# A change to a kernel

A Trainium2 kernel in Tile for eight cores. Each change is traced through the code before it is run; then its result is given, and at the end why.

## The inputs

From the reference program:

~~~python
kernel_name = 'mk_adj_preln_d1_adj_r2_a31870'
_drawn_inputs = setup_float32
def setup_float32(seed: int=0):
    np.random.seed(seed)
    _w = jnp.asarray
    def _rec_inputs():
        import jax
        import jax.numpy as jnp
        _gk = jax.random.key(0)
        x = -0.001547 + 1.001 * jax.random.normal(jax.random.fold_in(_gk, 1), (1354, 64), jnp.float32)
        _w = (1.0 + jnp.arange(1354, dtype=jnp.float32)) ** (-0.5)
        _w = _w / _w.mean()
        _pij = jnp.clip(0.0118168 * _w[:, None] * _w[None, :], 0.0, 1.0)
        _a = jax.random.uniform(jax.random.fold_in(_gk, 2), (1354, 1354)) < _pij
        _a = jnp.logical_or(_a, jnp.eye(1354, dtype=bool))
        _af = _a.astype(jnp.float32)
        _af = _af * jax.random.uniform(jax.random.fold_in(_gk, 3), (1354, 1354), jnp.float32, 0.05, 1)
        adj = _af
        return (x, adj)
    x, adj = _rec_inputs()
    def _L0_gnn_setup():
        import jax, jax.numpy as jnp
        import numpy as np
        def _laplacian(A):
            d = jnp.sum(A, axis=-1)
            dinv = 1.0 / jnp.sqrt(d)
            return A * dinv[:, None] * dinv[None, :]
        def _poly(A, theta):
            t = jax.nn.sigmoid(theta)
            N = A.shape[-1]
            P = jnp.eye(N, dtype=A.dtype)
            seg = P
            for i in range(theta.shape[0]):
                seg = seg @ A
                P = P + seg * t[i]
            return P
        key = jax.random.key(0)
        k1, k2, k3, k4 = jax.random.split(key, 4)
        N, DIN, DOUT, K_CHEB = (2048, 64, 64, 2)
        return {'x': jax.random.normal(k1, (N, DIN), dtype=jnp.float32), 'A': jax.random.uniform(k2, (N, N), dtype=jnp.float32), 'theta': jax.random.normal(k3, (K_CHEB,), dtype=jnp.float32), 'W': jax.random.normal(k4, (DOUT, DIN), dtype=jnp.float32) / np.float32(np.sqrt(DIN)), 'b': jnp.zeros((DOUT,), dtype=jnp.float32), 'k': 4}
    _L0_gnn_all = _L0_gnn_setup()
    _L0_gnn_in = {k: v for k, v in _L0_gnn_all.items() if k in ('theta', 'W', 'b')}
    del _L0_gnn_all
    return {'x': x, 'adj': adj, 'L0_gnn_theta': _L0_gnn_in['theta'], 'L0_gnn_W': _L0_gnn_in['W'], 'L0_gnn_b': _L0_gnn_in['b']}
def setup_float32(seed=0):
    import zlib
    import numpy as np
    out = dict(_drawn_inputs(seed))
    spreads = {'L0_gnn_b': (0.0, 0.1)}
    factors = {'L0_gnn_theta': 64.0}
    for name, (base, spread) in spreads.items():
        noise = np.random.default_rng([zlib.crc32(name.encode()), seed]).standard_normal(out[name].shape)
        drawn = base * np.exp(spread * noise) if base else spread * noise
        out[name] = jnp.asarray(drawn.astype(out[name].dtype))
    for name, factor in factors.items():
        out[name] = (out[name] * factor).astype(out[name].dtype)
    return out
def setup_inputs():
    return {k: jnp.asarray(v).astype(jnp.bfloat16) for k, v in setup_float32(0).items()}
~~~

## The kernel

This version passes the check below.

~~~python
import numpy as np
import ml_dtypes
import concourse.bass as bass
from concourse import mybir
F32 = mybir.dt.float32
BF = mybir.dt.bfloat16
AL = mybir.AluOpType
AF = mybir.ActivationFunctionType
AX = mybir.AxisListType
N = 1354
NT = 11
B2 = 1018
KP = [128] * 8 + [112] * 3
BC = [512, 512, 330]
SWD = [256, 256, 224]
def input_shard_spec():
    return {}
def kernel(tc, ins, outs):
    nc = tc.nc
    x, A, theta, W, b = (ins[k] for k in ("x", "adj", "L0_gnn_theta", "L0_gnn_W", "L0_gnn_b"))
    out = outs[0]
    bf = ml_dtypes.bfloat16
    ident_tab = nc.inline_tensor(np.eye(128, dtype=np.float32).astype(bf), name="ident_tab")
    e2 = np.zeros((42, 98 + 336), np.float32)
    for i in range(42):
        e2[i, 98 + 112 * (i // 14) + i % 14] = 1.0
    e2_tab = nc.inline_tensor(e2.astype(bf), name="e2_tab")
    with tc.sbuf_pool(name="sb", bufs=1) as sb, tc.psum_pool(name="ps", bufs=1) as ps, tc.manual_schedule():
        def T(shape, dt, name):
            return sb.tile(shape, dt, name=name)
        def bank(name, tag, dt=F32):
            return ps.tile([128, 512 if dt == F32 else 1024], dt, name=name, tag=tag)
        pid = nc.sync.partition_id()
        Ac1 = T([128, N], BF, "Ac1")
        T2f = T([128, N], BF, "T2f")
        At = [T([128, NT, BC[i]], BF, f"At{i}") for i in range(3)]
        IB = T([128, 128], BF, "IB")
        E2 = T([42, 336], BF, "E2")
        SW = T([106, 106], F32, "SW")
        th = T([128, 2], BF, "th")
        t = T([128, 2], F32, "t")
        bb = T([128, 64], BF, "bb")
        Wn = T([64, 64], BF, "Wn")
        xo = T([128, 2, 64], BF, "xo")
        zl = T([128, 128], BF, "zl")
        zr = T([128, 512], BF, "zr")
        KD = T([128, NT], F32, "KD")
        V2 = T([128, NT], BF, "V2")
        Q2 = T([128, 3, 2], BF, "Q2")
        QA = T([128, 2, 8], BF, "QA")
        I2 = T([128, 64], BF, "I2")
        qb2 = T([106, 736], F32, "qb2")
        g = T([128, NT, 64], BF, "g")
        YG1 = T([128, 8, 64], BF, "YG1")
        YG2 = T([112, 3, 64], BF, "YG2")
        own_d = T([128, 2], F32, "own_d")
        d1h = T([128, 2], F32, "d1h")
        eps = T([128, 1], F32, "eps")
        dum = T([128, 1], F32, "dum")
        jnk = T([128, N], BF, "jnk")
        jnk2 = T([42, N], BF, "jnk2")
        qb = T([128, N], F32, "qb")
        Z1 = T([128, N], F32, "Z1")
        Z2 = T([106, 736], F32, "Z2")
        def own1(src, c0, c1, i=None):
            i = pid if i is None else i
            return src[0:1024, c0:c1].rearrange("(p c) d -> p c d", c=8)[:, bass.ds(i, 1), :].rearrange(
                "p c d -> p (c d)")
        def own2(src, c0, c1, i=None):
            i = pid if i is None else i
            v = src[B2:N, c0:c1].rearrange("(t c p) d -> t c p d", t=3, c=8)
            return v[:, bass.ds(i, 1), :, :].rearrange("t c p d -> t (c p) d")
        def ktile(ap, s):
            if s < 8:
                return ap[:, 0:1024].rearrange("p (a c) -> p c a", c=8)[:, s, :]
            return ap[:, B2 + 112 * (s - 8):B2 + 112 * (s - 7)]
        hist = []
        def dma(depth, out_, in_, eng=None):
            i = (eng or nc.sync).dma_start(out=out_, in_=in_)
            if depth and len(hist) >= depth:
                tc.add_manual_dep(i.ins, hist[-depth].ins.name, mybir.DependencyInfo(
                    mybir.DependencyClass.Sync, mybir.DependencyReason.DATA), reason="pace loads")
            hist.append(i)
        def load(depth, s0, s1, i, eng=None):
            p = KP[s0]
            c0, c1 = 512 * i, 512 * i + BC[i]
            if s0 < 8:
                src = A[0:1024, c0:c1].rearrange("(a c) d -> a c d", c=8)[:, s0:s1, :]
            else:
                r = B2 + 112 * (s0 - 8)
                src = A[r:r + 112 * (s1 - s0), c0:c1].rearrange("(s a) d -> a s d", a=112)
            dma(depth, At[i][0:p, s0:s1, :], src, eng)
        nc.vector.memset(T2f[32:64, :], 0.0)
        nc.vector.memset(own_d[:], 1.0)
        nc.gpsimd.memset(zl[:], 0.0)
        nc.gpsimd.memset(zr[:], 0.0)
        nc.gpsimd.memset(KD[:, 8:NT], 1.0)
        nc.gpsimd.memset(eps[:], 1e-5)
        nc.gpsimd.memset(dum[:], 1.0)
        pidv = nc.vector.partition_id()
        pidg = nc.gpsimd.partition_id()
        nc.gpsimd.dma_start(out=xo[:, 0, :], in_=own1(x, 0, 64, pidg))
        nc.gpsimd.dma_start(out=xo[0:42, 1, :], in_=own2(x, 0, 64, pidg))
        nc.gpsimd.dma_start(out=Wn[:], in_=W[:, :])
        with tc.collective(replica_groups=[list(range(8))], sems=6,
                           shared_outs=[KD[:], V2[:], Q2[:], QA[:], g[:], YG1[:], YG2[:]]) as cc:
            sem = cc.sems
            def gather(i, o1, o2, K1, K2, K):
                i1 = cc.remote_dma_broadcast_einops(K1, o1, remote_sem=sem[i], repeat="R p f -> S p R f")
                i2 = cc.remote_dma_broadcast_einops(K2, o2, remote_sem=sem[i],
                                                    repeat="R (t p) f -> S (R p) t f", sizes={"p": 14})
                cc.wait_inc(sem[i], i1 + i2, acquire=[K[:]])
            dma(0, th[:], theta[:].unsqueeze(0).broadcast_to([128, 2]), nc.scalar)
            dma(0, IB[:], ident_tab[:, :], nc.scalar)
            load(0, 0, 1, 0, nc.scalar)
            dma(0, T2f[0:42, :], own2(A, 0, N))
            dma(0, Ac1[:, 0:1024], own1(A, 0, 1024))
            dma(0, Ac1[:, 1024:N], own1(A, 1024, N))
            load(0, 1, 2, 0)
            dma(0, T2f[64:106, 0:1020], own2(A, 4, 1024))
            for s in range(2, NT):
                load(6, s, s + 1, 0)
                if s == 6:
                    dma(6, T2f[64:106, B2:1242], own2(A, 1130, N))
            for s in range(NT):
                load(6, s, s + 1, 1)
            for s0, s1 in ((0, 2), (2, 4), (4, 6), (6, 8), (8, 10), (10, 11)):
                load(5, s0, s1, 2)
            U1 = [bank(f"U1_{i}", f"u1_{i}") for i in range(3)]
            U2 = [bank(f"U2_{i}", f"u2_{i}") for i in range(3)]
            for u, w in ((U1[0], 512), (U2[0], 256), (U1[1], 512), (U2[1], 256), (U2[2], 256), (U1[2], 512)):
                nc.tensor.matmul(u[:, 0:w], zl[:], zr[:, 0:w], start=True, stop=True, skip_group_check=True)
            def warm(n):
                for _ in range(n):
                    nc.tensor.matmul(U1[2][:], zl[:], zr[:], start=True, stop=True, skip_group_check=True)
            nc.scalar.activation(t[:], th[:], AF.Sigmoid)
            nc.scalar.sqrt(dum[:], dum[:])
            AT = T([128, NT, 170], BF, "AT")
            pA = bank("pA0", "A", BF)
            pB = bank("pB0", "B", BF)
            def rowsum(j, src, acc):
                nc.vector.tensor_scalar(out=j, in0=src, scalar1=1.0, scalar2=0.0, op0=AL.mult, op1=AL.add,
                                        accum_out=acc)
            stt = T([128, 2, 6], F32, "stt")
            mv = T([128, 2, 2], F32, "mv")
            rs = T([128, 2], F32, "rs")
            hh = T([128, 2, 64], BF, "hh")
            hT = T([64, 170], BF, "hT")
            WT = T([64, 64], BF, "WT")
            go = T([128, 2, 64], BF, "go")
            xb = T([128, 2, 64], F32, "xb")
            PO = [128, 42]
            rowsum(jnk2[:], T2f[0:42, :], own_d[0:42, 1:2])
            rowsum(jnk[:, 0:1024], Ac1[:, 0:1024], d1h[:, 0:1])
            rowsum(jnk[:, 1024:N], Ac1[:, 1024:N], d1h[:, 1:2])
            nc.vector.tensor_add(own_d[:, 0:1], d1h[:, 0:1], d1h[:, 1:2])
            gather(0, own_d[:, 0:1], own_d[0:42, 1:2], KD[:, 0:8].unsqueeze(2), KD[0:112, 8:NT].unsqueeze(2), KD)
            for s in range(NT):
                nc.tensor.transpose(pB[0:KP[s], s * 42:(s + 1) * 42], ktile(T2f[0:42, :], s), IB[0:42, 0:42])
            for s in range(8):
                nc.tensor.transpose(pA[:, s * 128:(s + 1) * 128], ktile(Ac1[:], s), IB[:])
            for s in range(8, NT):
                nc.tensor.transpose(pB[0:112, 462 + (s - 8) * 128:462 + (s - 7) * 128], ktile(Ac1[:], s), IB[:])
            def pre1(i):
                nc.scalar.activation(U1[i][:, 0:BC[i]], Ac1[:, 512 * i:512 * i + BC[i]], AF.Identity, scale=t[:, 0:1])
            def pre2(i):
                if i < 2:
                    nc.scalar.activation(
                        U2[i][0:106, 0:256].rearrange("p (a c) -> p a c", c=4),
                        T2f[0:106, 512 * i:512 * i + 512].rearrange("p (a c) -> p a c", c=8)[:, :, 0:4],
                        AF.Identity, scale=t[0:106, 0:1])
                else:
                    nc.scalar.activation(U2[i][0:106, 0:224], T2f[0:106, B2:1242], AF.Identity, scale=t[0:106, 0:1])
            pre1(0)
            nc.scalar.copy(AT[:, 0:4, 42:170], pA[:, 0:512].rearrange("p (s c) -> p s c", c=128))
            nc.scalar.copy(AT[:, 4:8, 42:170], pA[:, 512:1024].rearrange("p (s c) -> p s c", c=128))
            pre2(0)
            nc.vector.tensor_copy(AT[:, 0:8, 0:42], pB[:, 0:336].rearrange("p (s c) -> p s c", c=42))
            nc.vector.tensor_copy(AT[0:112, 8:NT, 0:42], pB[0:112, 336:462].rearrange("p (s c) -> p s c", c=42))
            nc.vector.tensor_copy(AT[0:112, 8:NT, 42:170], pB[0:112, 462:846].rearrange("p (s c) -> p s c", c=128))
            nc.gpsimd.memset(AT[0:6, 8, :], 0.0)
            def diag(i):
                lo, hi = 64 * i, 64 * i + 64
                v = U1[i][:].rearrange("p (a c) -> p a c", c=8)[lo:hi, :, bass.ds(pidv, 1)].rearrange(
                    "p a c -> p (a c)")
                nc.vector.scalar_tensor_tensor(out=v, in0=IB[lo:hi, lo:hi], scalar=own_d[lo:hi, 0:1], in1=v,
                                               op0=AL.mult, op1=AL.add)
            diag(0)
            nc.gpsimd.tensor_copy(I2[0:64, :], IB[0:64, 0:64])
            nc.gpsimd.tensor_copy(I2[64:128, :], IB[64:128, 64:128])
            nc.gpsimd.dma_start(out=E2[:], in_=e2_tab[:, bass.ds(98 - pidg * 14, 336)])
            nc.gpsimd.dma_start(out=bb[:], in_=b[:].unsqueeze(0).broadcast_to([128, 64]))
            nc.gpsimd.memset(Z2[:], 0.0)
            nc.gpsimd.memset(qb2[:], 0.0)
            nc.gpsimd.memset(SW[:], 0.0)
            nc.gpsimd.tensor_copy(SW[0:42, 64:106], IB[0:42, 0:42])
            nc.gpsimd.tensor_copy(SW[64:106, 0:42], IB[64:106, 64:106])
            DG2 = T([42, 2, 42], BF, "DG2")
            rdo = T([128, 2], F32, "rdo")
            sd = T([128, 2], F32, "sd")
            al = T([128, 2], F32, "al")
            ga = T([128, 2], F32, "ga")
            warm(4)
            def matvec(V, nm, tag):
                s_ = bank(nm, tag)
                for c, o in ((0, 42), (1, 0)):
                    for s in range(NT):
                        p = KP[s]
                        nc.tensor.matmul(s_[:, c:c + 1], AT[0:p, s, o:o + 128], V[0:p, s:s + 1],
                                         start=(s == 0), stop=(s == NT - 1))
                return s_
            L = T([128, NT, 170], BF, "L")
            rd = T([128, NT], F32, "rd")
            rdt = T([128, NT], F32, "rdt")
            V1 = T([128, NT], BF, "V1")
            def lscale(s, eng, two=False):
                p = KP[s]
                if two:
                    eng.tensor_scalar(out=L[0:p, s, :], in0=AT[0:p, s, :], scalar1=rd[0:p, s:s + 1],
                                      scalar2=t[0:p, 1:2], op0=AL.mult, op1=AL.mult)
                elif eng is nc.scalar:
                    nc.scalar.activation(L[0:p, s, :], AT[0:p, s, :], AF.Identity, scale=rdt[0:p, s:s + 1])
                else:
                    eng.tensor_scalar_mul(L[0:p, s, :], AT[0:p, s, :], rdt[0:p, s:s + 1])
            def main1(i, ks):
                for s in ks:
                    nc.tensor.matmul(U1[i][:, 0:BC[i]], L[0:KP[s], s, 42:170], At[i][0:KP[s], s, :],
                                     start=False, stop=(s == NT - 1), skip_group_check=True)
            def main2(i, ks):
                for s in ks:
                    p = KP[s]
                    kw = dict(start=False, stop=(s == NT - 1), skip_group_check=True)
                    if i < 2:
                        v = At[i][0:p, s, :].rearrange("p (a c) -> p a c", c=8)
                        nc.tensor.matmul(U2[i][0:42, 0:256], L[0:p, s, 0:42], v[:, :, 0:4], **kw)
                        nc.tensor.matmul(U2[i][64:106, 0:256], L[0:p, s, 0:42], v[:, :, 4:8], **kw)
                    else:
                        nc.tensor.matmul(U2[i][0:42, 6:168], L[0:p, s, 0:42], At[2][0:p, s, 0:162], **kw)
                        nc.tensor.matmul(U2[i][64:106, 56:224], L[0:p, s, 0:42], At[2][0:p, s, 162:330], **kw)
            nc.vector.reciprocal(rd[:], KD[:])
            lscale(0, nc.vector, True)
            lscale(1, nc.vector, True)
            nc.vector.tensor_scalar_mul(rdt[:], rd[:], t[:, 1:2])
            nc.scalar.sqrt(V1[:], rd[:])
            for s, e in ((2, 0), (3, 1), (4, 0), (5, 0), (6, 1), (7, 0), (8, 0), (9, 1), (10, 0)):
                lscale(s, nc.scalar if e else nc.vector)
            nc.vector.reciprocal(rdo[:], own_d[:])
            nc.scalar.sqrt(sd[:], own_d[:])
            pre1(1)
            pre2(1)
            main1(0, range(0, 4))
            mv1 = matvec(V1, "mv1", "A")
            main1(0, range(4, NT))
            Vo = T([128, 2], BF, "Vo")
            be = T([128, 2], F32, "be")
            nc.vector.tensor_mul(Vo[:], mv1[:, 0:2], rdo[:])
            gather(1, Vo[:, 0:1], Vo[0:42, 1:2], V2[:, 0:8].unsqueeze(2), V2[0:112, 8:NT].unsqueeze(2), V2)
            nc.vector.tensor_scalar_mul(al[:], sd[:], t[:, 1:2])
            nc.vector.tensor_scalar_mul(ga[:], sd[:], t[:, 0:1])
            nc.vector.tensor_mul(be[:], mv1[:, 0:2], ga[:])
            nc.vector.tensor_add(be[:], be[:], own_d[:])
            diag(1)
            pre1(2)
            pre2(2)
            for r in range(2):
                nc.vector.bn_stats(out=stt[0:PO[r], r, :], in_=xo[0:PO[r], r, :])
            for r in range(2):
                nc.vector.bn_aggr(out=mv[0:PO[r], r, :], in_=stt[0:PO[r], r, :])
            for r in range(2):
                nc.scalar.activation(rs[0:PO[r], r:r + 1], mv[0:PO[r], r, 1:2], AF.Sqrt, bias=eps[0:PO[r], :])
            for r in range(2):
                nc.vector.reciprocal(rs[0:PO[r], r:r + 1], rs[0:PO[r], r:r + 1])
            for r in range(2):
                p = PO[r]
                nc.vector.tensor_scalar(out=hh[0:p, r, :], in0=xo[0:p, r, :], scalar1=mv[0:p, r, 0:1],
                                        scalar2=rs[0:p, r:r + 1], op0=AL.subtract, op1=AL.mult)
            mv2 = matvec(V2, "mv2", "A")
            wv = T([128, 2], F32, "wv")
            qo = T([128, 2], F32, "qo")
            Qo = T([128, 2, 2], BF, "Qo")
            nc.vector.tensor_mul(wv[:], mv2[:, 0:2], al[:])
            nc.vector.tensor_add(wv[:], wv[:], be[:])
            nc.vector.reciprocal(wv[:], wv[:])
            nc.scalar.sqrt(Qo[:, :, 0], wv[:])
            nc.scalar.sqrt(qo[:], wv[:])
            nc.vector.tensor_sub(Qo[:, :, 1], qo[:], Qo[:, :, 0])
            inc = 0
            for i in range(2):
                for h in range(2):
                    inc += cc.remote_dma_broadcast_einops(
                        QA[64 * h:64 * h + 64, i, :].unsqueeze(2), Qo[64 * i:64 * i + 64, 0, h:h + 1],
                        remote_sem=sem[2], repeat="R p f -> S p R f")
            inc += cc.remote_dma_broadcast_einops(Q2[0:112, :, :], Qo[0:42, 1, :], remote_sem=sem[2],
                                                  repeat="R (t p) f -> S (R p) t f", sizes={"p": 14})
            cc.wait_inc(sem[2], inc, acquire=[QA[:], Q2[:]])
            main2(0, range(0, 5))
            pf = bank("pf", "B", BF)
            nc.tensor.transpose(pf[0:64, 0:64], Wn[:], IB[0:64, 0:64])
            nc.tensor.transpose(pf[0:64, 64:192], hh[:, 0, :], IB[:])
            nc.tensor.transpose(pf[0:64, 192:234], hh[0:42, 1, :], IB[0:42, 0:42])
            nc.scalar.copy(WT[:], pf[0:64, 0:64])
            nc.scalar.activation(hT[:], pf[0:64, 64:234], AF.Relu)
            main2(0, range(5, NT))
            pg = bank("pg", "B")
            nc.tensor.matmul(pg[:, 0:64], hT[:, 0:128], WT[:], start=True, stop=True)
            nc.tensor.matmul(pg[0:42, 64:128], hT[:, 128:170], WT[:], start=True, stop=True)
            nc.scalar.copy(go[:, 0, :], pg[:, 0:64])
            nc.scalar.copy(go[0:42, 1, :], pg[0:42, 64:128])
            gather(3, go[:, 0, :], go[0:42, 1, :], g[:, 0:8, :], g[0:112, 8:NT, :], g)
            nc.gpsimd.memset(g[0:6, 8, :], 0.0)
            nc.vector.tensor_scalar_mul(DG2[:, 0, :], IB[0:42, 0:42], own_d[0:42, 1:2])
            nc.vector.scalar_tensor_tensor(out=DG2[:, 1, :], in0=IB[0:42, 0:42], scalar=own_d[0:42, 1:2],
                                           in1=DG2[:, 0, :], op0=AL.mult, op1=AL.subtract)
            def expand(i, tag):
                pq = bank(f"pq{i}", tag)
                if i < 2:
                    v = pq[:].rearrange("p (a c) -> p c a", c=8)
                    for s in range(8):
                        nc.tensor.matmul(v[:, s, :], QA[:, i, s:s + 1].broadcast_to([128, 128]), I2[:],
                                         start=True, stop=True)
                else:
                    for s in range(8, NT):
                        a = 6 if s == 8 else 0
                        c = B2 + 112 * (s - 8) + a - 1024
                        for h in range(2):
                            nc.tensor.matmul(pq[:, c:c + 112 - a], Q2[0:112, s - 8, h:h + 1].broadcast_to([112, 128]),
                                             IB[0:112, a:112], start=(h == 0), stop=(h == 1))
                nc.scalar.copy(qb[:, 512 * i:512 * i + BC[i]], pq[:, 0:BC[i]])
                c0 = 256 * i
                if i < 2:
                    v = qb[:, 512 * i:512 * i + 512].rearrange("p (a c) -> p a c", c=8)
                    for lo, c in ((0, 0), (64, 4)):
                        nc.gpsimd.tensor_copy(qb2[lo:lo + 42, c0:c0 + 256].rearrange("p (a c) -> p a c", c=4),
                                              v[lo:lo + 42, :, c:c + 4])
                else:
                    nc.gpsimd.tensor_copy(qb2[0:42, c0 + 6:c0 + 168], qb[0:42, 1024:1186])
                    nc.gpsimd.tensor_copy(qb2[64:106, c0 + 56:c0 + 224], qb[64:106, 1186:N])
            m1 = T([128, 3, 8], F32, "m1")
            m2 = T([106, 3, 8], F32, "m2")
            c2 = T([106, 16], F32, "c2")
            f1 = T([128, 8], F32, "f1")
            f2 = T([106, 8], F32, "f2")
            def score1(i):
                c0, c1 = 512 * i, 512 * i + BC[i]
                nc.vector.tensor_mul(Z1[:, c0:c1], U1[i][:, 0:BC[i]], qb[:, c0:c1])
                nc.vector.max(out=m1[:, i, :], in_=Z1[:, c0:c1])
            def score2(i):
                c0, w = 256 * i, SWD[i]
                nc.vector.tensor_mul(Z2[:, c0:c0 + w], U2[i][0:106, 0:w], qb2[:, c0:c0 + w])
                nc.vector.max(out=m2[:, i, :], in_=Z2[:, c0:c0 + w])
            M1 = T([128, N], BF, "M1")
            M2 = T([106, 736], BF, "M2")
            MT1 = T([128, NT, 128], BF, "MT1")
            MT2 = T([128, 6, 106], BF, "MT2")
            def mask(Mt, Zt, f, c0, c1):
                nc.vector.scalar_tensor_tensor(out=Mt[:, c0:c1], in0=Zt[:, c0:c1], scalar=f[:, 3:4],
                                               in1=Zt[:, c0:c1], op0=AL.is_ge, op1=AL.mult)
            expand(0, "A")
            score1(0)
            score2(0)
            expand(1, "B")
            main2(1, range(0, NT))
            score2(1)
            nc.gpsimd.tensor_tensor(out=xb[:, 0, :], in0=xo[:, 0, :], in1=bb[:], op=AL.add)
            nc.gpsimd.tensor_tensor(out=xb[0:42, 1, :], in0=xo[0:42, 1, :], in1=bb[0:42], op=AL.add)
            main1(1, range(0, 4))
            expand(2, "A")
            for h in range(2):
                nc.tensor.matmul(U2[2][0:42, 6:168], DG2[:, h, :], E2[:, 6:168], start=False, stop=True,
                                 skip_group_check=True)
                nc.tensor.matmul(U2[2][64:106, 56:224], DG2[:, h, :], E2[:, 168:336], start=False, stop=True,
                                 skip_group_check=True)
            main2(2, range(NT))
            score2(2)
            nc.vector.max(out=c2[:, 0:8], in_=m2[:].rearrange("p a b -> p (a b)"))
            main1(1, range(4, 9))
            s_ = bank("sw", "u2_0")
            nc.tensor.matmul(s_[0:106, 0:8], SW[:], c2[:, 0:8], start=True, stop=True)
            main1(1, range(9, NT))
            nc.vector.tensor_copy(c2[:, 8:16], s_[0:106, 0:8])
            nc.vector.max(out=f2[:], in_=c2[:])
            mask(M2, Z2, f2, 0, 736)
            score1(1)
            def mtrans2():
                pm = bank("pm2", "u2_1", BF)
                mf = M2[:, 0:512].rearrange("p (a c) -> p c a", c=4)
                for k in range(4):
                    nc.tensor.transpose(pm[:, k * 128:k * 128 + 106], mf[:, k, :], IB[0:106, 0:106])
                for k in range(2):
                    nc.tensor.transpose(pm[0:112, (4 + k) * 128:(4 + k) * 128 + 106],
                                        M2[:, 512 + 112 * k:624 + 112 * k], IB[0:106, 0:106])
                pv = pm[:, 0:768].rearrange("p (s c) -> p s c", c=128)
                nc.scalar.copy(MT2[:, 0:4, :], pv[:, 0:4, 0:106])
                nc.scalar.copy(MT2[0:112, 4:6, :], pv[0:112, 4:6, 0:106])
            main1(2, range(0, 8))
            mtrans2()
            main1(2, range(8, NT))
            score1(2)
            nc.vector.max(out=f1[:], in_=m1[:].rearrange("p a b -> p (a b)"))
            def mask1(c):
                if c < 2:
                    z = Z1[:, 0:1024].rearrange("p (a c) -> p a c", c=8)[:, :, 4 * c:4 * c + 4]
                    m = M1[:, 0:1024].rearrange("p (a c) -> p a c", c=8)[:, :, 4 * c:4 * c + 4]
                else:
                    z, m = Z1[:, 1024:N], M1[:, 1024:N]
                nc.vector.scalar_tensor_tensor(out=m, in0=z, scalar=f1[:, 3:4], in1=z, op0=AL.is_ge, op1=AL.mult)
            def mtrans1(tag, ss, eng):
                pm = bank(f"pm1_{ss[0]}", tag, BF)
                for k, s in enumerate(ss):
                    nc.tensor.transpose(pm[0:KP[s], k * 128:(k + 1) * 128], ktile(M1[:], s), IB[:])
                p = KP[ss[0]]
                d, v = MT1[0:p, ss[0]:ss[-1] + 1, :], pm[0:p, 0:len(ss) * 128].rearrange("p (s c) -> p s c", c=128)
                if eng is nc.scalar:
                    nc.scalar.copy(d, v)
                else:
                    nc.vector.tensor_copy(d, v)
            y1 = bank("y1", "B")
            y2 = bank("y2", "u2_2")
            prods = [(k, o, k + (4 if o else 0)) for k in range(4) for o in (0, 64)]
            prods += [(4, 0, 8), (4, 64, 9), (5, 0, 9), (5, 64, 10)]
            for k, (c, o, s) in enumerate(prods):
                nc.tensor.matmul(y2[0:42, 0:64], MT2[0:KP[s], c, o:o + 42], g[0:KP[s], s, :], start=(k == 0),
                                 stop=(k == len(prods) - 1))
            yo1 = T([128, 64], BF, "yo1")
            yo2 = T([42, 64], BF, "yo2")
            def ymm1(ss):
                for s in ss:
                    nc.tensor.matmul(y1[:, 0:64], MT1[0:KP[s], s, :], g[0:KP[s], s, :], start=(s == 0),
                                     stop=(s == NT - 1))
            mask1(0)
            mtrans1("A", (0, 1, 2, 3), nc.scalar)
            nc.vector.scalar_tensor_tensor(out=yo2[:], in0=y2[0:42, 0:64], scalar=qo[0:42, 1:2], in1=xb[0:42, 1, :],
                                           op0=AL.mult, op1=AL.add)
            i2 = cc.remote_dma_broadcast_einops(YG2[:], yo2[:], remote_sem=sem[4],
                                                repeat="R (t p) f -> S (R p) t f", sizes={"p": 14})
            mask1(1)
            mtrans1("u2_0", (4, 5, 6, 7), nc.scalar)
            mask1(2)
            mtrans1("u1_2", (8, 9, 10), nc.vector)
            ymm1(range(8))
            ymm1((8, 9, 10))
            cc.wait_inc(sem[4], i2, acquire=[YG2[:]])
            nc.vector.scalar_tensor_tensor(out=yo1[:], in0=y1[:, 0:64], scalar=qo[:, 0:1], in1=xb[:, 0, :],
                                           op0=AL.mult, op1=AL.add)
            i1 = cc.remote_dma_broadcast_einops(YG1[:], yo1[:], remote_sem=sem[5], repeat="R p f -> S p R f")
            cc.wait_inc(sem[5], i1, acquire=[YG1[:]])
        nc.scalar.dma_start(out=out[1130:N, :].rearrange("(t p) d -> p t d", p=112), in_=YG2[:, 1:3, :])
        nc.scalar.dma_start(out=out[1024:1130, :], in_=YG2[6:112, 0, :])
        nc.sync.dma_start(out=out[0:1024, :].rearrange("(p c) d -> p c d", c=8), in_=YG1[:])
~~~

## The check

Each version is built for the chip and then run in the instruction-level simulator with its race detector on. The run must end, and the outputs must be finite and agree with the reference within bounds. A version can fail by a data race, a semaphore race, a deadlock, NaN or inf, wrong values, a read of memory that it has not written, or a refusal by the build. The simulator fills memory that was never written with NaN and refuses most reads of bytes that still belong to an earlier tile. Tile gives a tile its slot at its first write; tiles of one tag take their slots in the order in which the code first writes them, while other ready work may be reordered; a deadlock over slots is found when the kernel is built.

## Change 1, to the kernel above

~~~diff
--- before.py
+++ after.py
@@ -35,7 +35,7 @@
         T2f = T([128, N], BF, "T2f")
         At = [T([128, NT, BC[i]], BF, f"At{i}") for i in range(3)]
         IB = T([128, 128], BF, "IB")
-        E2 = T([42, 336], BF, "E2")
+        E2 = T([106, 224], BF, "E2")
         SW = T([106, 106], F32, "SW")
         th = T([128, 2], BF, "th")
         t = T([128, 2], F32, "t")
@@ -54,8 +54,9 @@
         YG1 = T([128, 8, 64], BF, "YG1")
         YG2 = T([112, 3, 64], BF, "YG2")
         own_d = T([128, 2], F32, "own_d")
-        d1h = T([128, 2], F32, "d1h")
+        d1h = T([128, 3], F32, "d1h")
         eps = T([128, 1], F32, "eps")
+        d2s = T([106, 1], F32, "d2s")
         dum = T([128, 1], F32, "dum")
         jnk = T([128, N], BF, "jnk")
         jnk2 = T([42, N], BF, "jnk2")
@@ -91,17 +92,29 @@
                 src = A[r:r + 112 * (s1 - s0), c0:c1].rearrange("(s a) d -> a s d", a=112)
             dma(depth, At[i][0:p, s0:s1, :], src, eng)
         nc.vector.memset(T2f[32:64, :], 0.0)
+        nc.vector.memset(d2s[:], 0.0)
         nc.vector.memset(own_d[:], 1.0)
         nc.gpsimd.memset(zl[:], 0.0)
         nc.gpsimd.memset(zr[:], 0.0)
         nc.gpsimd.memset(KD[:, 8:NT], 1.0)
         nc.gpsimd.memset(eps[:], 1e-5)
         nc.gpsimd.memset(dum[:], 1.0)
+        nc.vector.memset(Z2[:], 0.0)
+        nc.vector.memset(qb2[:], 0.0)
+        nc.vector.memset(SW[:], 0.0)
+        nc.vector.memset(E2[:], 0.0)
         pidv = nc.vector.partition_id()
         pidg = nc.gpsimd.partition_id()
         nc.gpsimd.dma_start(out=xo[:, 0, :], in_=own1(x, 0, 64, pidg))
         nc.gpsimd.dma_start(out=xo[0:42, 1, :], in_=own2(x, 0, 64, pidg))
         nc.gpsimd.dma_start(out=Wn[:], in_=W[:, :])
+        for o, a, c in ((0, 0, 0), (64, 168, 56)):
+            nc.gpsimd.dma_start(out=E2[o:o + 42, c:c + 168], in_=e2_tab[:, bass.ds(98 + a - pidg * 14, 168)])
+        nc.gpsimd.dma_start(out=bb[:], in_=b[:].unsqueeze(0).broadcast_to([128, 64]))
+        nc.gpsimd.tensor_copy(SW[0:42, 64:106], IB[0:42, 0:42])
+        nc.gpsimd.tensor_copy(SW[64:106, 0:42], IB[64:106, 64:106])
+        nc.gpsimd.tensor_copy(I2[0:64, :], IB[0:64, 0:64])
+        nc.gpsimd.tensor_copy(I2[64:128, :], IB[64:128, 64:128])
         with tc.collective(replica_groups=[list(range(8))], sems=6,
                            shared_outs=[KD[:], V2[:], Q2[:], QA[:], g[:], YG1[:], YG2[:]]) as cc:
             sem = cc.sems
@@ -151,10 +164,13 @@
             xb = T([128, 2, 64], F32, "xb")
             PO = [128, 42]
             rowsum(jnk2[:], T2f[0:42, :], own_d[0:42, 1:2])
-            rowsum(jnk[:, 0:1024], Ac1[:, 0:1024], d1h[:, 0:1])
+            rowsum(jnk[:, 0:512], Ac1[:, 0:512], d1h[:, 0:1])
+            nc.scalar.activation(jnk[:, 512:1024], Ac1[:, 512:1024], AF.Identity, accum_out=d1h[:, 2:3])
             rowsum(jnk[:, 1024:N], Ac1[:, 1024:N], d1h[:, 1:2])
-            nc.vector.tensor_add(own_d[:, 0:1], d1h[:, 0:1], d1h[:, 1:2])
+            nc.vector.scalar_tensor_tensor(out=own_d[:, 0:1], in0=d1h[:, 0:1], scalar=d1h[:, 1:2], in1=d1h[:, 2:3],
+                                           op0=AL.add, op1=AL.add)
             gather(0, own_d[:, 0:1], own_d[0:42, 1:2], KD[:, 0:8].unsqueeze(2), KD[0:112, 8:NT].unsqueeze(2), KD)
+            nc.gpsimd.dma_start(out=d2s[64:106, :], in_=own_d[0:42, 1:2])
             for s in range(NT):
                 nc.tensor.transpose(pB[0:KP[s], s * 42:(s + 1) * 42], ktile(T2f[0:42, :], s), IB[0:42, 0:42])
             for s in range(8):
@@ -178,7 +194,7 @@
             nc.vector.tensor_copy(AT[:, 0:8, 0:42], pB[:, 0:336].rearrange("p (s c) -> p s c", c=42))
             nc.vector.tensor_copy(AT[0:112, 8:NT, 0:42], pB[0:112, 336:462].rearrange("p (s c) -> p s c", c=42))
             nc.vector.tensor_copy(AT[0:112, 8:NT, 42:170], pB[0:112, 462:846].rearrange("p (s c) -> p s c", c=128))
-            nc.gpsimd.memset(AT[0:6, 8, :], 0.0)
+            nc.vector.memset(AT[0:6, 8, :], 0.0)
             def diag(i):
                 lo, hi = 64 * i, 64 * i + 64
                 v = U1[i][:].rearrange("p (a c) -> p a c", c=8)[lo:hi, :, bass.ds(pidv, 1)].rearrange(
@@ -186,16 +202,6 @@
                 nc.vector.scalar_tensor_tensor(out=v, in0=IB[lo:hi, lo:hi], scalar=own_d[lo:hi, 0:1], in1=v,
                                                op0=AL.mult, op1=AL.add)
             diag(0)
-            nc.gpsimd.tensor_copy(I2[0:64, :], IB[0:64, 0:64])
-            nc.gpsimd.tensor_copy(I2[64:128, :], IB[64:128, 64:128])
-            nc.gpsimd.dma_start(out=E2[:], in_=e2_tab[:, bass.ds(98 - pidg * 14, 336)])
-            nc.gpsimd.dma_start(out=bb[:], in_=b[:].unsqueeze(0).broadcast_to([128, 64]))
-            nc.gpsimd.memset(Z2[:], 0.0)
-            nc.gpsimd.memset(qb2[:], 0.0)
-            nc.gpsimd.memset(SW[:], 0.0)
-            nc.gpsimd.tensor_copy(SW[0:42, 64:106], IB[0:42, 0:42])
-            nc.gpsimd.tensor_copy(SW[64:106, 0:42], IB[64:106, 64:106])
-            DG2 = T([42, 2, 42], BF, "DG2")
             rdo = T([128, 2], F32, "rdo")
             sd = T([128, 2], F32, "sd")
             al = T([128, 2], F32, "al")
@@ -242,38 +248,23 @@
             lscale(1, nc.vector, True)
             nc.vector.tensor_scalar_mul(rdt[:], rd[:], t[:, 1:2])
             nc.scalar.sqrt(V1[:], rd[:])
-            for s, e in ((2, 0), (3, 1), (4, 0), (5, 0), (6, 1), (7, 0), (8, 0), (9, 1), (10, 0)):
+            mv1 = matvec(V1, "mv1", "A")
+            main1(0, range(0, 6))
+            nc.vector.reciprocal(rdo[:], own_d[:])
+            for s, e in ((2, 0), (3, 1), (4, 0), (5, 0)):
                 lscale(s, nc.scalar if e else nc.vector)
-            nc.vector.reciprocal(rdo[:], own_d[:])
-            nc.scalar.sqrt(sd[:], own_d[:])
-            pre1(1)
-            pre2(1)
-            main1(0, range(0, 4))
-            mv1 = matvec(V1, "mv1", "A")
-            main1(0, range(4, NT))
             Vo = T([128, 2], BF, "Vo")
             be = T([128, 2], F32, "be")
             nc.vector.tensor_mul(Vo[:], mv1[:, 0:2], rdo[:])
             gather(1, Vo[:, 0:1], Vo[0:42, 1:2], V2[:, 0:8].unsqueeze(2), V2[0:112, 8:NT].unsqueeze(2), V2)
+            for s, e in ((6, 1), (7, 0), (8, 0), (9, 1), (10, 0)):
+                lscale(s, nc.scalar if e else nc.vector)
+            nc.scalar.sqrt(sd[:], own_d[:])
             nc.vector.tensor_scalar_mul(al[:], sd[:], t[:, 1:2])
             nc.vector.tensor_scalar_mul(ga[:], sd[:], t[:, 0:1])
             nc.vector.tensor_mul(be[:], mv1[:, 0:2], ga[:])
             nc.vector.tensor_add(be[:], be[:], own_d[:])
-            diag(1)
-            pre1(2)
-            pre2(2)
-            for r in range(2):
-                nc.vector.bn_stats(out=stt[0:PO[r], r, :], in_=xo[0:PO[r], r, :])
-            for r in range(2):
-                nc.vector.bn_aggr(out=mv[0:PO[r], r, :], in_=stt[0:PO[r], r, :])
-            for r in range(2):
-                nc.scalar.activation(rs[0:PO[r], r:r + 1], mv[0:PO[r], r, 1:2], AF.Sqrt, bias=eps[0:PO[r], :])
-            for r in range(2):
-                nc.vector.reciprocal(rs[0:PO[r], r:r + 1], rs[0:PO[r], r:r + 1])
-            for r in range(2):
-                p = PO[r]
-                nc.vector.tensor_scalar(out=hh[0:p, r, :], in0=xo[0:p, r, :], scalar1=mv[0:p, r, 0:1],
-                                        scalar2=rs[0:p, r:r + 1], op0=AL.subtract, op1=AL.mult)
+            nc.vector.tensor_copy(d2s[0:42, :], own_d[0:42, 1:2])
             mv2 = matvec(V2, "mv2", "A")
             wv = T([128, 2], F32, "wv")
             qo = T([128, 2], F32, "qo")
@@ -293,24 +284,27 @@
             inc += cc.remote_dma_broadcast_einops(Q2[0:112, :, :], Qo[0:42, 1, :], remote_sem=sem[2],
                                                   repeat="R (t p) f -> S (R p) t f", sizes={"p": 14})
             cc.wait_inc(sem[2], inc, acquire=[QA[:], Q2[:]])
-            main2(0, range(0, 5))
-            pf = bank("pf", "B", BF)
-            nc.tensor.transpose(pf[0:64, 0:64], Wn[:], IB[0:64, 0:64])
-            nc.tensor.transpose(pf[0:64, 64:192], hh[:, 0, :], IB[:])
-            nc.tensor.transpose(pf[0:64, 192:234], hh[0:42, 1, :], IB[0:42, 0:42])
-            nc.scalar.copy(WT[:], pf[0:64, 0:64])
-            nc.scalar.activation(hT[:], pf[0:64, 64:234], AF.Relu)
-            main2(0, range(5, NT))
-            pg = bank("pg", "B")
-            nc.tensor.matmul(pg[:, 0:64], hT[:, 0:128], WT[:], start=True, stop=True)
-            nc.tensor.matmul(pg[0:42, 64:128], hT[:, 128:170], WT[:], start=True, stop=True)
-            nc.scalar.copy(go[:, 0, :], pg[:, 0:64])
-            nc.scalar.copy(go[0:42, 1, :], pg[0:42, 64:128])
-            gather(3, go[:, 0, :], go[0:42, 1, :], g[:, 0:8, :], g[0:112, 8:NT, :], g)
-            nc.gpsimd.memset(g[0:6, 8, :], 0.0)
-            nc.vector.tensor_scalar_mul(DG2[:, 0, :], IB[0:42, 0:42], own_d[0:42, 1:2])
-            nc.vector.scalar_tensor_tensor(out=DG2[:, 1, :], in0=IB[0:42, 0:42], scalar=own_d[0:42, 1:2],
-                                           in1=DG2[:, 0, :], op0=AL.mult, op1=AL.subtract)
+            pre1(1)
+            diag(1)
+            pre2(1)
+            pre2(2)
+            nc.vector.scalar_tensor_tensor(out=U2[2][0:106, 0:224], in0=E2[:], scalar=d2s[:], in1=U2[2][0:106, 0:224],
+                                           op0=AL.mult, op1=AL.add)
+            pre1(2)
+            main1(0, range(6, NT))
+            main2(0, range(0, NT))
+            for r in range(2):
+                nc.vector.bn_stats(out=stt[0:PO[r], r, :], in_=xo[0:PO[r], r, :])
+            for r in range(2):
+                nc.vector.bn_aggr(out=mv[0:PO[r], r, :], in_=stt[0:PO[r], r, :])
+            for r in range(2):
+                nc.scalar.activation(rs[0:PO[r], r:r + 1], mv[0:PO[r], r, 1:2], AF.Sqrt, bias=eps[0:PO[r], :])
+            for r in range(2):
+                nc.vector.reciprocal(rs[0:PO[r], r:r + 1], rs[0:PO[r], r:r + 1])
+            for r in range(2):
+                p = PO[r]
+                nc.vector.tensor_scalar(out=hh[0:p, r, :], in0=xo[0:p, r, :], scalar1=mv[0:p, r, 0:1],
+                                        scalar2=rs[0:p, r:r + 1], op0=AL.subtract, op1=AL.mult)
             def expand(i, tag):
                 pq = bank(f"pq{i}", tag)
                 if i < 2:
@@ -340,14 +334,16 @@
             c2 = T([106, 16], F32, "c2")
             f1 = T([128, 8], F32, "f1")
             f2 = T([106, 8], F32, "f2")
-            def score1(i):
+            def zmul1(i):
                 c0, c1 = 512 * i, 512 * i + BC[i]
                 nc.vector.tensor_mul(Z1[:, c0:c1], U1[i][:, 0:BC[i]], qb[:, c0:c1])
-                nc.vector.max(out=m1[:, i, :], in_=Z1[:, c0:c1])
-            def score2(i):
+            def zmax1(i):
+                nc.vector.max(out=m1[:, i, :], in_=Z1[:, 512 * i:512 * i + BC[i]])
+            def zmul2(i):
                 c0, w = 256 * i, SWD[i]
                 nc.vector.tensor_mul(Z2[:, c0:c0 + w], U2[i][0:106, 0:w], qb2[:, c0:c0 + w])
-                nc.vector.max(out=m2[:, i, :], in_=Z2[:, c0:c0 + w])
+            def zmax2(i):
+                nc.vector.max(out=m2[:, i, :], in_=Z2[:, 256 * i:256 * i + SWD[i]])
             M1 = T([128, N], BF, "M1")
             M2 = T([106, 736], BF, "M2")
             MT1 = T([128, NT, 128], BF, "MT1")
@@ -356,22 +352,21 @@
                 nc.vector.scalar_tensor_tensor(out=Mt[:, c0:c1], in0=Zt[:, c0:c1], scalar=f[:, 3:4],
                                                in1=Zt[:, c0:c1], op0=AL.is_ge, op1=AL.mult)
             expand(0, "A")
-            score1(0)
-            score2(0)
             expand(1, "B")
+            zmul1(0)
+            zmul2(0)
+            zmax1(0)
+            zmax2(0)
             main2(1, range(0, NT))
-            score2(1)
+            zmul2(1)
+            zmax2(1)
             nc.gpsimd.tensor_tensor(out=xb[:, 0, :], in0=xo[:, 0, :], in1=bb[:], op=AL.add)
             nc.gpsimd.tensor_tensor(out=xb[0:42, 1, :], in0=xo[0:42, 1, :], in1=bb[0:42], op=AL.add)
             main1(1, range(0, 4))
             expand(2, "A")
-            for h in range(2):
-                nc.tensor.matmul(U2[2][0:42, 6:168], DG2[:, h, :], E2[:, 6:168], start=False, stop=True,
-                                 skip_group_check=True)
-                nc.tensor.matmul(U2[2][64:106, 56:224], DG2[:, h, :], E2[:, 168:336], start=False, stop=True,
-                                 skip_group_check=True)
             main2(2, range(NT))
-            score2(2)
+            zmul2(2)
+            zmax2(2)
             nc.vector.max(out=c2[:, 0:8], in_=m2[:].rearrange("p a b -> p (a b)"))
             main1(1, range(4, 9))
             s_ = bank("sw", "u2_0")
@@ -379,8 +374,9 @@
             main1(1, range(9, NT))
             nc.vector.tensor_copy(c2[:, 8:16], s_[0:106, 0:8])
             nc.vector.max(out=f2[:], in_=c2[:])
+            zmul1(1)
             mask(M2, Z2, f2, 0, 736)
-            score1(1)
+            zmax1(1)
             def mtrans2():
                 pm = bank("pm2", "u2_1", BF)
                 mf = M2[:, 0:512].rearrange("p (a c) -> p c a", c=4)
@@ -392,10 +388,23 @@
                 pv = pm[:, 0:768].rearrange("p (s c) -> p s c", c=128)
                 nc.scalar.copy(MT2[:, 0:4, :], pv[:, 0:4, 0:106])
                 nc.scalar.copy(MT2[0:112, 4:6, :], pv[0:112, 4:6, 0:106])
-            main1(2, range(0, 8))
+            main1(2, range(0, NT))
+            pf = bank("pf", "u1_1", BF)
+            nc.tensor.transpose(pf[0:64, 0:64], Wn[:], IB[0:64, 0:64])
+            nc.tensor.transpose(pf[0:64, 64:192], hh[:, 0, :], IB[:])
+            nc.tensor.transpose(pf[0:64, 192:234], hh[0:42, 1, :], IB[0:42, 0:42])
+            nc.scalar.copy(WT[:], pf[0:64, 0:64])
+            nc.scalar.activation(hT[:], pf[0:64, 64:234], AF.Relu)
+            pg = bank("pg", "u1_1")
+            nc.tensor.matmul(pg[:, 0:64], hT[:, 0:128], WT[:], start=True, stop=True)
+            nc.tensor.matmul(pg[0:42, 64:128], hT[:, 128:170], WT[:], start=True, stop=True)
+            nc.scalar.copy(go[:, 0, :], pg[:, 0:64])
+            nc.scalar.copy(go[0:42, 1, :], pg[0:42, 64:128])
+            gather(3, go[:, 0, :], go[0:42, 1, :], g[:, 0:8, :], g[0:112, 8:NT, :], g)
+            nc.gpsimd.memset(g[0:6, 8, :], 0.0)
             mtrans2()
-            main1(2, range(8, NT))
-            score1(2)
+            zmul1(2)
+            zmax1(2)
             nc.vector.max(out=f1[:], in_=m1[:].rearrange("p a b -> p (a b)"))
             def mask1(c):
                 if c < 2:
@@ -418,9 +427,6 @@
             y2 = bank("y2", "u2_2")
             prods = [(k, o, k + (4 if o else 0)) for k in range(4) for o in (0, 64)]
             prods += [(4, 0, 8), (4, 64, 9), (5, 0, 9), (5, 64, 10)]
-            for k, (c, o, s) in enumerate(prods):
-                nc.tensor.matmul(y2[0:42, 0:64], MT2[0:KP[s], c, o:o + 42], g[0:KP[s], s, :], start=(k == 0),
-                                 stop=(k == len(prods) - 1))
             yo1 = T([128, 64], BF, "yo1")
             yo2 = T([42, 64], BF, "yo2")
             def ymm1(ss):
@@ -429,14 +435,17 @@
                                      stop=(s == NT - 1))
             mask1(0)
             mtrans1("A", (0, 1, 2, 3), nc.scalar)
+            mask1(1)
+            mtrans1("u2_0", (4, 5, 6, 7), nc.scalar)
+            mask1(2)
+            mtrans1("u1_0", (8, 9, 10), nc.vector)
+            for k, (c, o, s) in enumerate(prods):
+                nc.tensor.matmul(y2[0:42, 0:64], MT2[0:KP[s], c, o:o + 42], g[0:KP[s], s, :], start=(k == 0),
+                                 stop=(k == len(prods) - 1))
             nc.vector.scalar_tensor_tensor(out=yo2[:], in0=y2[0:42, 0:64], scalar=qo[0:42, 1:2], in1=xb[0:42, 1, :],
                                            op0=AL.mult, op1=AL.add)
             i2 = cc.remote_dma_broadcast_einops(YG2[:], yo2[:], remote_sem=sem[4],
                                                 repeat="R (t p) f -> S (R p) t f", sizes={"p": 14})
-            mask1(1)
-            mtrans1("u2_0", (4, 5, 6, 7), nc.scalar)
-            mask1(2)
-            mtrans1("u1_2", (8, 9, 10), nc.vector)
             ymm1(range(8))
             ymm1((8, 9, 10))
             cc.wait_inc(sem[4], i2, acquire=[YG2[:]])
~~~

### Trace

1. The diff, in order.
 - E2 becomes [106, 224] BF (was [42, 336]).
 - d1h widens to three columns; d2s [106, 1] F32 is new.
 - The prologue gains vector memsets of d2s, Z2, qb2, SW and E2. On the GpSimd queue it gains two E2 loads, the bb load, two SW copies from IB and two I2 copies from IB, all before `with tc.collective`.
 - The row sum of Ac1 becomes three parts, one on ScalarE with `accum_out=d1h[:, 2:3]`; a DMA copies own_d to d2s[64:106].
 - The `AT[0:6, 8, :]` memset moves to vector; the old GpSimd block and DG2 go.
 - mv1 and `main1(0, range(0, 6))` move ahead of the lscale loop, which splits into 2..5 and 6..10.
 - sd, pre1, pre2, diag and the bn work move; d2s[0:42] is written; a vector instruction adds E2*d2s to U2[2].
 - score splits into zmul and zmax; the DG2 matmuls go.
 - pf and pg move from tag B to u1_1, with gather 3 late; the y2 products follow the mtrans1 calls, and the last mtrans1 uses u1_0.

2. E2 and d2s shapes. The table is 98 + 336 = 434 columns wide. The first load takes 98 - 14*pid, 168 wide: 98..266 for core 0 and 0..168 for core 7. The second starts at 266 - 14*pid: 266..434 for core 0, exactly the end, and 168..336 for core 7. Destinations are E2[0:42, 0:168] and E2[64:106, 56:224], inside 224. The rest is zeroed by `nc.vector.memset(E2[:], 0.0)`, traced before the loads. Bounds close.

3. The moved copies: `nc.gpsimd.tensor_copy(SW[0:42, 64:106], IB[0:42, 0:42])`, then SW[64:106, 0:42], I2[0:64], I2[64:128], all reading IB. Who writes IB before them? The writes traced ahead are T2f[32:64], d2s, own_d, zl, zr, KD[:, 8:NT], eps, dum, Z2, qb2, SW, E2, then the DMAs to xo, Wn, E2 and bb. None names IB. The only write to IB in the kernel is `dma(0, IB[:], ident_tab[:, :], nc.scalar)`, the second load inside the collective block, textually after all four copies.
 In the version before, the copies came after `diag(0)`, well after that load, so a read-after-write dependency existed.

4. Could the reordering freedom of Tile rescue the copies? Dependencies follow the order in which accesses are traced. A read traced before a write makes the write wait for the read, not the reverse. The load of IB is therefore held behind the four copies, and they run with IB empty. IB is moreover a tile with no earlier write, so it has not even received its slot when the first copy wants it. The read is of memory never written, on every schedule and on all eight cores.

5. Row sum. `nc.scalar.activation(jnk[:, 512:1024], ..., accum_out=d1h[:, 2:3])` sums columns 512..1023; the two rowsum calls cover 0..511 and 1024..1353. Together they give 512 + 512 + 330 = 1354. The Trainium skill's ScalarE page gives ACTIVATE an accumulator output that adds along the free dim. The combination `(d1h0 + d1h1) + d1h2` is written to own_d[:, 0:1] before gather 0. This closes.

6. d2s: the memset covers 0..105, the DMA writes 64..105 from own_d[0:42, 1:2], and the vector copy writes 0..41, all traced before the U2[2] addition. That addition has in0 E2 and scalar d2s in SBUF and one tensor input from PSUM, all starting at partition 0, with an F32 PSUM output of 224 columns. Legal. pre2(2) writes the same 224 columns first, and main2(2) adds onto them later. Closes.

7. The lscale split. L is written by lscale(0) and lscale(1). Then come `mv1 = matvec(V1, "mv1", "A")` and `main1(0, range(0, 6))`. By hand: s=0 reads L[0:128, 0, 42:170], written; s=1 written; s=2 reads L[0:128, 2, 42:170]. Who wrote slot 2? `for s, e in ((2, 0), (3, 1), (4, 0), (5, 0))` stands after the main1 call. The same holds for s=3, 4 and 5.
 L has no other writer, so four stationary operands of 128x128 are read before anything is written there. The later lscale writes are ordered behind these matmuls. The simulator's fill there is NaN. The trip s=6 of `main1(0, range(6, NT))` comes after the second lscale loop and is in order.

8. A second question on main1: does it also start before U1[0] is prepared? pre1(0) and diag(0) stand earlier, so U1[0] holds the theta term. Only L is at fault.

9. pre1(1), diag(1) and the U2 preparations now follow the wait on sem[2] but still precede `main1(1, ...)`, `main2(1, ...)` and `main2(2, ...)`. The zero matmuls that set the written bits are unchanged. Closes.

10. Pool tags. pf at u1_1 is first written after `zmul1(1)`, the last reader of U1[1]; pg follows pf after two ScalarE reads. pm1_8 at u1_0 follows zmul1(0). y1 at B follows pq1, read by the copy into qb. y2 at u2_2 follows zmul2(2). Each successor's first write comes after the previous holder's last traced access, so no slot cycle appears.

11. Gathers and semaphores. gather 3 keeps sem[3] and one wait; its consumers, the y2 products and ymm1, stand after it, and the `g[0:6, 8, :]` memset is after the wait. sem[4] and sem[5] each keep one broadcast stream and one wait. No semaphore gains a second stream.

12. Ranking. Two reads come before any write. The first met is IB by the GpSimd copies into SW and I2, in the prologue and certain on every schedule. The second is L slots 2 to 5 in `main1(0, range(0, 6))`, equally certain but later. A build complaint over the slotless IB is another possible form, but the event itself is a read of memory never written. The forecast is a failure by such a read, first at the copies from IB.

Verdict before the run: it reads memory that it has not written, or goes out of bounds (chance of passing: 2 in 100).

### Result

The version read memory that it had not written, or went out of bounds.

~~~text
concourse.bass_interp.WorkerFailure: Worker process crashed during simulation: 1 (exit code 1), 2 (exit code 1), 3 (exit code 1), 4 (exit code 1), 5 (exit code 1), 6 (exit code 1), 7 (exit code 1), 8 (exit code 1)
Worker 1 raised RuntimeError: Attempt to read data for sbuf tensor IB_109 (id: 11) accessed memory that's uninitialized
(The other workers' errors are in this exception's `raised`, and on stderr.)
~~~

## Trying a fix

Step 3 found it: worker 1's IB_109 (id: 11) is `IB`, read by the prologue copies before its only load. The load moves ahead, so the copies stay early. Step 7's same slip, `L` slots 2 to 5, is mended by moving `main1(0, range(0, 6))` behind their `lscale` calls.

~~~diff
--- before.py
+++ after.py
@@ -109,4 +109,5 @@
         nc.gpsimd.dma_start(out=xo[0:42, 1, :], in_=own2(x, 0, 64, pidg))
         nc.gpsimd.dma_start(out=Wn[:], in_=W[:, :])
+        dma(0, IB[:], ident_tab[:, :], nc.scalar)
         for o, a, c in ((0, 0, 0), (64, 168, 56)):
             nc.gpsimd.dma_start(out=E2[o:o + 42, c:c + 168], in_=e2_tab[:, bass.ds(98 + a - pidg * 14, 168)])
@@ -125,5 +126,4 @@
                 cc.wait_inc(sem[i], i1 + i2, acquire=[K[:]])
             dma(0, th[:], theta[:].unsqueeze(0).broadcast_to([128, 2]), nc.scalar)
-            dma(0, IB[:], ident_tab[:, :], nc.scalar)
             load(0, 0, 1, 0, nc.scalar)
             dma(0, T2f[0:42, :], own2(A, 0, N))
@@ -250,8 +250,8 @@
             nc.scalar.sqrt(V1[:], rd[:])
             mv1 = matvec(V1, "mv1", "A")
-            main1(0, range(0, 6))
             nc.vector.reciprocal(rdo[:], own_d[:])
             for s, e in ((2, 0), (3, 1), (4, 0), (5, 0)):
                 lscale(s, nc.scalar if e else nc.vector)
+            main1(0, range(0, 6))
             Vo = T([128, 2], BF, "Vo")
             be = T([128, 2], F32, "be")
~~~

Each copy from `IB` now depends on its load, and slots 0 to 5 of `L` are written before the six matmuls. `hist` keeps its length, and the first paced load still names entry 2, the load of slice 0, so pacing is unchanged. No tile grows. The remaining risk is a hidden fault in the new ScalarE row sum, the two E2 loads, or the late pf and pg bank reuse; the recount finds none, so a pass is likely. Chance of passing: 85 in 100.

The patched version passed the check.

The run confirms that the two moves together pass; neither was tested alone, no message ever showed the `L` fault, and the patched version was not run on a chip. The patch cures the fault and keeps the copies in the prologue. It gives up only the `IB` load's place behind the `th` load. The move of `main1(0, range(0, 6))` leaves TensorE's own order of instructions as it was. The code shows no other place to mend.

## Why change 1 failed

Tile takes dependencies from the order in which accesses are traced: a read traced before the only write gets no wait for it, and the write must wait for the read. In the passing kernel the copies stood after `diag(0)`, so the load preceded them, and every `lscale` call preceded `main1(0, range(0, 4))`.

The results would be wrong on a chip too. The two copied blocks of `SW` and all of `I2` would hold whatever bytes lay in `IB` before its load; `I2` feeds `expand` for the first two column blocks and `SW` feeds the partition swap before `f2`.

The trace in hindsight. The forecast was right. Step 3 decided it, with the direction of the dependency in step 4.

Step 4's "it has not even received its slot when the first copy wants it" rests on the check's rule that a tile gets its slot at its first write. Step 12's "build complaint over the slotless IB" was only offered as another possible form, and the result rules it out: the kernel was built, and the simulator failed on a named SBUF tensor.

Step 7's second fault, `main1(0, range(0, 6))` before `L` slots 2 to 5 are written, recounts correctly: only `lscale(0` and `lscale(1` precede it. No message shows it, so the runs do not confirm it by themselves. The patched version lacks it, because there `main1(0, range(0, 6))` follows the loop over slots 2 to 5.

To carry over. When instructions are hoisted ahead of a block, as with constant-building copies or matmuls here, look up the write of every tile they read and confirm that it is traced earlier; a later load will not be pulled forward.
